# A change to a kernel

A Trainium2 kernel in raw Bass. Each change is traced through the code before it is run; then its result is given, and at the end why.

## The inputs

From the reference program:

~~~python
kernel_name = 'mk_conv_attn_hybrid_d4_conv_nchw512_r4_bdd4ac'
~~~

The reference program's inputs, by name, type and shape:

~~~text
x: float32 [2, 128, 16, 16]
L0_conv_wq: float32 [16, 128]
L0_conv_bq: float32 [16]
L0_conv_wk: float32 [16, 128]
L0_conv_bk: float32 [16]
L0_conv_wv: float32 [128, 128]
L0_conv_bv: float32 [128]
L0_conv_gamma_pos: float32 [1]
L0_conv_gamma_chan: float32 [1]
L0_conv_alpha: float32 [1]
L0_conv_beta: float32 [1]
L1_conv_weight: float32 [128, 128, 3, 3]
L1_conv_bias: float32 [128]
L1_conv_mask_weight: float32 [128]
L1_conv_filter: float32 [128, 1]
L2_attn_W_Q: float32 [128, 128]
L2_attn_b_Q: float32 [128]
L2_attn_W_K: float32 [128, 128]
L2_attn_b_K: float32 [128]
L2_attn_W_V: float32 [128, 128]
L2_attn_b_V: float32 [128]
L2_attn_W_O: float32 [128, 128]
L2_attn_b_O: float32 [128]
L2_ffn_Wr: float32 [8, 128]
L2_ffn_br: float32 [8]
L2_ffn_W1: float32 [8, 128, 256]
L2_ffn_b1: float32 [8, 256]
L2_ffn_W2: float32 [8, 256, 128]
L2_ffn_b2: float32 [8, 128]
L3_attn_l_in_w: float32 [384, 128]
L3_attn_l_in_b: float32 [384]
L3_attn_l_out_w: float32 [128, 128]
L3_attn_l_out_b: float32 [128]
L3_attn_g_in_w: float32 [384, 128]
L3_attn_g_in_b: float32 [384]
L3_attn_g_out_w: float32 [128, 128]
L3_attn_g_out_b: float32 [128]
L3_attn_ffn_w1: float32 [512, 128]
L3_attn_ffn_b1: float32 [512]
L3_attn_ffn_w2: float32 [128, 512]
L3_attn_ffn_b2: float32 [128]
L3_attn_ln1_g: float32 [128]
L3_attn_ln1_b: float32 [128]
L3_attn_ln2_g: float32 [128]
L3_attn_ln2_b: float32 [128]
L3_ffn_gate_w: float32 [128, 16]
L3_ffn_routing_bias: float32 [16]
L3_ffn_w1: float32 [16, 128, 1365]
L3_ffn_w2: float32 [16, 128, 1365]
L3_ffn_w3: float32 [16, 1365, 128]
L3_ffn_sw1: float32 [128, 1365]
L3_ffn_sw2: float32 [128, 1365]
L3_ffn_sw3: float32 [1365, 128]
~~~

## The kernel

This version passes the check below. Parts that the changes do not touch are left out, as marked.

~~~python
from contextlib import ExitStack
import concourse.bass as bass
from concourse import mybir
F32 = mybir.dt.float32
BF16 = mybir.dt.bfloat16
F32R = mybir.dt.float32r
ALU = mybir.AluOpType
ACT = mybir.ActivationFunctionType
AX = mybir.AxisListType
C = 128
B = 2
SIDE = 16
PIX = SIDE * SIDE
N = B * PIX
NT = N // 128
C8 = C // 8
GROUP = 4
HEADS, HD = 8, 16
# ... lines 19 to 21 left out
E3, K3, H3 = 16, 4, 1365
HT = -(-H3 // 128)
H_LAST = H3 - (HT - 1) * 128
H_PAD = HT * 128
# ... lines 26 to 35 left out
GROUPS = [(0, 4), (4, 8), (8, HT)]
# ... lines 37 to 55 left out
    return out, at
CONV_AT, CONV_N = columns(CONV_COLS)
ATT_AT, ATT_N = columns(ATT_COLS)
L3_AT, L3_N = columns(L3_COLS)
ROW_AT, ROW_N = columns(ROWS)
LN_ATT2, LN_FFN2, LN_ATT3, LN_MID3, LN_END3, LN_FFN3 = range(6)
WARM_START = 5
WARM_MASK = 20
# ... lines 64 to 70 stand in the diff
WINDOWS = [(0, 0, 128 - WINDOW), (128 - 2 * WINDOW, 128 - WINDOW, 128 + WINDOW), (128, 128 + WINDOW, PIX)]
EDGE_Q, EDGE_K = 2 * WINDOW, 4 * WINDOW
EDGE = EDGE_Q * HEADS
ROWS4 = 4
HALVES = 2
MAXIMA = [("g", b, t) for b in range(B) for t in range(2)] + [("l", b, None) for b in range(B)]
UNITS = [("g", b, j) for b in range(B) for j in range(2)] + [("l", b, None) for b in range(B)]
# ... lines 78 to 84 left out
    before = [ROWS4 * v + q + 1 for v in range(u) for q in range(ROWS4) if UNIT_BANKS[v][q] == UNIT_BANKS[u][r]]
# ... lines 86 to 88 left out
def build(nc, x_in, conv_w, taps_w, att_w, experts2_w, b2_w, l3_w, rows_w, sw1_in, sw2_in, sw3_in, w1_in, w2_in, w3_in, sorted_rows, out):
    with ExitStack() as ctx:
        sems = {}
        def sem(name):
            if name not in sems:
                sems[name] = ctx.enter_context(nc.semaphore(name))
            return sems[name]
        def sb(name, shape, dt=F32):
            return ctx.enter_context(nc.sbuf_tensor(name, shape, dt))
# ... lines 98 to 102 left out
        def late(phase, shape):
            return room(phase, shape, late_room, LATE)
        def room(phase, shape, place=shared_room, size=ROOM):
            parts, n = shape[0], 1
            for m in shape[1:]:
# ... lines 108 to 112 left out
            letters = "abcd"[:len(shape) - 1]
            if len(letters) == 1:
                return view
            return view.rearrange(f"p ({' '.join(letters)}) -> p {' '.join(letters)}",
                                  **dict(zip(letters, shape[1:])))
        bank = [ctx.enter_context(nc.psum_tensor(f"bank{i}", [128, 512], F32)) for i in range(8)]
# ... lines 119 to 137 left out
        ident = sb("ident", [128, 128])
# ... lines 139 to 141 left out
        ones = sb("ones", [128, 128])
# ... lines 143 to 178 left out
        gvar = sb("gvar", [128, B])
        gr = sb("gr", [128, 4, B])
# ... lines 181 to 196 left out
        t5 = sb("t5", [128, NT, C])
        token_rows = sb("token_rows", [128, NT, ROW_W])
        y = [None if k == LN_END3 else token_rows[:, :, 0:C] if k == LN_FFN3 else sb(f"y{k}", [128, NT, C])
             for k in range(6)]
        yT = [None if k == LN_END3 else sb(f"yT{k}", [128, N]) for k in range(6)]
        lst = sb("lst", [128, NT, 6])
        lmv = sb("lmv", [128, 6, NT, 2])
        lve = sb("lve", [128, 6, NT])
        lsd = sb("lsd", [128, 6, NT])
        lr0 = sb("lr0", [128, 6, NT])
        nothing = sb("nothing", [1, 1])
        eps = sb("eps", [128, 1])
        lra = sb("lra", [128, 2, NT])
        lr = sb("lr", [128, 6, NT])
# ... lines 211 to 292 left out
        w1 = [[sb(f"w1_0{x}", [128, H_PAD]) for x in range(2)], [late("late", [128, H_PAD]) for x in range(2)]]
        w2 = [[sb(f"w2_0{x}", [128, H_PAD]) for x in range(2)], [late("late", [128, H_PAD]) for x in range(2)]]
        w3 = [[sb(f"w3_0{x}", [128, HT, C]) for x in range(2)], [late("late", [128, HT, C]) for x in range(2)]]
        silu = room("mixture", [128, 2, 512])
        hs = room("mixture", [128, 3, N])
        he = room("mixture", [128, 2, HT, SLOTS])
# ... lines 299 to 309 left out
        def _(sp):
# ... lines 311 to 319 left out
            sp.dma_start(sorted_rows.rearrange("k p w -> p k w"), blank[:].unsqueeze(1).broadcast_to([128, STEPS3, ROW_W]))\
                .then_inc(sem("rows_blank"), 16)
            for e in range(STEPS2, E2):
                p = e % STEPS2
                sp.wait_ge(sem("expert2_mm"), CREDIT + e - STEPS2 + 1)
                sp.dma_start(ew2[p][:], experts2_w[e, :, :]).then_inc(sem(f"ew2_in{p}"), 16)
            def load_up(p, x, a1, a2):
# ... lines 327 to 343 stand in the diff
            def is_other(k, x):
                return sp.value_load(plan_int[0:1, 1, x, :, :].rearrange("a i l -> a (i l)")[:, bass.ds(k, 1)],
                                     min_val=0, max_val=1)
            sp.wait_ge(sem("plan_ready"), 1)
            first = [expert(0, x) for x in range(2)]
            for x in range(2):
                load_up(1, x, *up_weights(first[x]))
# ... lines 351 to 355 left out
            sp.wait_ge(sem("sb_mm"), HT)
# ... lines 357 to 359 left out
            def load_rows(p, k):
                sp.wait_ge(sem("spread_ready"), k)
                sp.dma_start(slot_rows[:, p, :], sorted_rows[bass.ds(k, 1), :, :].rearrange("k p w -> (k p) w"))\
                    .then_inc(sem(f"rows_in{p}"), 16)
            def load_step(p, k):
# ... lines 365 to 368 left out
                for x in range(2):
                    with sp.If(other[x] > 0):
                        load_up(p, x, *up_weights(e[x]))
                    with sp.If(other[x] < 1):
                        sp.sem_inc(sem(f"up_in{p}{x}"), 32)
                sp.wait_ge(sem("down_mm"), k + 1)
                sp.sem_inc(sem("down_seen"), 1)
                for x in range(2):
# ... lines 377 to 383 stand in the diff
            with sp.Fori(1, n_pairs) as i:
                load_step(1, 2 * i)
                load_step(0, 2 * i + 1)
            single = sp.value_load(pairs_int[0:1, 1:2], min_val=0, max_val=1)
            with sp.If(single > 0):
                load_step(1, 2 * n_pairs)
            with sp.If(single < 1):
# ... lines 391 to 395 left out
        def _(pool):
# ... lines 397 to 405 left out
            make(nc.gpsimd.memset(ident[:], 0.0))
            make(select(ident[:], [[-1, 128]], 0, 1, ALU.not_equal, 1.0))
            make(nc.gpsimd.memset(eps[:], EPS))
            nc.gpsimd.memset(ones[:], 1.0).then_inc(sem("ident_made"), 1)
# ... lines 410 to 437 left out
            make(nc.gpsimd.tensor_copy(ident_bf[:], ident[:]))
# ... lines 439 to 454 left out
            pool.sem_inc(sem("masks_made"), 1)
            pool.wait_ge(sem("pad_ready"), B)
            for x in range(2):
                make(nc.gpsimd.memset(w1[0][x][:, H3:H_PAD], 0.0))
                make(nc.gpsimd.memset(w2[0][x][:, H3:H_PAD], 0.0))
# ... lines 460 to 464 left out
            pool.sem_inc(sem("values_made"), 1)
            pool.wait_ge(sem("plan_ready"), 1)
            for x in range(2):
                make(nc.gpsimd.memset(w1[1][x][:, H3:H_PAD], 0.0))
                make(nc.gpsimd.memset(w2[1][x][:, H3:H_PAD], 0.0))
            pool.sem_inc(sem("values_made"), 1)
# ... lines 471 to 473 left out
            for t in range(NT):
                for c in range(K3):
                    at = t * K3 + c
                    nc.gpsimd.indirect_dma_start(every_row, bass.IndirectOffsetOnAxis(ap=row_no[:, at:at + 1], axis=0),
                                                 token_rows[:, t, :], None).then_inc(sem("rows_sorted"), 16)
        @block.tensor
        def _(pe):
            mm = nc.tensor.matmul
            tr = nc.tensor.transpose
            def keep_warm(b, products):
                for _ in range(products):
                    mm(bank[b][:, :], ones_bf[:], ones_bf[:].unsqueeze(1).broadcast_to([128, 4, 128]),
                       start=True, stop=True)
            pe.sem_inc(sem("expert2_mm"), CREDIT)
            pe.sem_inc(sem("down_mm"), 1)
            pe.sem_inc(sem("scatter_mm"), 1)
            pe.sem_inc(sem("b3_mm"), len(GROUPS))
            pe.wait_ge(sem("ones_bf_made"), 1)
            keep_warm(7, WARM_START)
# ... lines 493 to 498 left out
            for t in range(NT):
                last = tr(bank[3][:, 128 * t:128 * t + 128], xf[:, 128 * t:128 * t + 128], ident[:])
# ... lines 501 to 519 left out
            for b in range(B):
                keep_warm(7, WARM_ATTEND0[b])
                pe.wait_ge(sem("p0_ready"), 4 * b + 4)
                for j in range(2):
                    for t in range(2):
                        last = tr(bank[b][:, j * PIX + 128 * t:j * PIX + 128 * t + 128],
                                  p0[:, b, t, 128 * j:128 * j + 128], ident[:])
                last.then_inc(sem("p0T_mm"), 1)
            pe.wait_ge(sem("pc_ready"), B)
            for b in range(B):
                last = tr(bank[2][:, C * b:C * b + C], pc[:, b, :], ident[:])
            last.then_inc(sem("pcT_mm"), 1)
            keep_warm(7, WARM_ATTEND0[2])
# ... lines 533 to 540 left out
            keep_warm(4, WARM_GROUP[0])
# ... lines 542 to 544 left out
            keep_warm(4, WARM_GROUP[1])
            pe.wait_ge(sem("moments_ready"), 2)
            mm(bank[1][:, 0:B], group_mean[:], gdev[:], start=True, stop=True).then_inc(sem("group_mm"), 1)
            keep_warm(5, WARM_MASK)
            pe.wait_ge(sem("taps_in"), 16)
            def turn_x2(b):
                pe.wait_ge(sem("x2_ready"), b + 1)
                for t in range(2):
                    last = tr(bank[7 if b else 3][:, 128 * t:128 * t + 128], x2[:, b, 128 * t:128 * t + 128], ident[:])
# ... lines 554 to 564 left out
            def ln_transpose(k, b, spare):
                keep_warm(spare, WARM_NORM[k])
                for t in range(NT):
                    pe.wait_ge(sem("y_ready"), NT * turn_of(k) + t + 1)
                    tr(bank[b + t // 2][:, 128 * (t % 2):128 * (t % 2) + 128], y[k][:, t, :], ident[:]).then_inc(sem("yT_mm"), 1)
                keep_warm(spare, WARM_COPY)
# ... lines 571 to 577 left out
            ln_transpose(LN_ATT2, 4, spare=6)
            pe.wait_ge(sem("att_in"), 16)
            yt = yT[LN_ATT2]
            images_product(bank[0], ca("WK"), LN_ATT2).then_inc(sem("k2_mm"), 1)
            for t in range(NT):
                mm(bank[1][:, 128 * t:128 * t + 128], yt[:, 128 * t:128 * t + 128], ca("WQ"), start=(t == 0),
                   stop=False, skip_group_check=True)
# ... lines 585 to 588 left out
            for t in range(NT):
                pe.wait_ge(sem("kqb_ready"), t // 2 + 1)
                last = mm(bank[1][:, 128 * t:128 * t + 128], kqb[:, t // 2, :], ident[:], start=False,
                          stop=(t == NT - 1), skip_group_check=True)
            last.then_inc(sem("q2_mm"), 1)
            pe.wait_ge(sem("t2_ready"), 1)
            for b in range(B):
                pe.wait_ge(sem("ek_ready"), b + 1)
                for t in range(2):
                    last = tr(bank[3][:, (2 * b + t) * 128:(2 * b + t) * 128 + 128], ek[:, b, 128 * t:128 * t + 128],
                              ident[:])
# ... lines 600 to 609 left out
            for t in range(NT):
                last = tr(bank[3][:, 128 * t:128 * t + 128], eq[:, t, :], ident[:])
# ... lines 612 to 623 left out
            for t in range(NT):
                last = mm(bank[7][:, 128 * t:128 * t + 128],
                          rden2[:, t, :, :].rearrange("p h c -> p (h c)"), ident[:],
# ... lines 627 to 633 left out
            ln_transpose(LN_FFN2, 4, spare=2)
            yt = yT[LN_FFN2]
            for t in range(NT):
                wait_turned(LN_FFN2, t // 2)
# ... lines 638 to 640 left out
            wait_turned(LN_FFN2, B - 1)
# ... lines 642 to 650 left out
            def output2(i, p):
                e = STEPS2 * i + p
                pe.wait_ge(sem("y2_added"), e + 1)
                for half in range(2):
                    pe.wait_ge(sem("h2_ready"), 2 * CREDIT + 2 * e + half + 1)
                    for t in range(NT):
                        last = mm(bank[2 + p % 2][:, 128 * t:128 * t + 128],
# ... lines 658 to 660 left out
                                  skip_group_check=True)
# ... lines 662 to 669 left out
            for t in range(NT):
                last = tr(bank[0][0:E2, 128 * t:128 * t + 128], comb2[:, t, :], ident[:])
# ... lines 672 to 678 left out
            ln_transpose(LN_ATT3, 2, spare=0)
            pe.wait_ge(sem("l3_in"), 16)
            yt = yT[LN_ATT3]
            def weights3(s, n):
                return c3(("g_in", "l_in")[s])[:, C * n:C * n + C]
            def queries_keys(s, halves=range(HALVES)):
                for half in halves:
# ... lines 686 to 688 left out
                    if s == 0 and half == 0:
                        last = images_product(bank[4], weights3(s, 2), LN_ATT3)
# ... lines 691 to 707 left out
            def add_band(to):
                mm(to[:, :], ident_bf[:], band[:].unsqueeze(1).broadcast_to([128, 4, 128]), start=True, stop=False,
                   skip_group_check=True)
            def score(to, s, half, r, one, other, n, first):
                rows4 = slice(32 * r, 32 * r + 32)
                return mm(to, one[s][half][rows4, first[0]:first[0] + 128], other[s][half][rows4, first[1]:first[1] + n],
                          start=(s == 0), stop=True, tile_position=(32 * r, 0), skip_group_check=True)
# ... lines 715 to 740 left out
            def turn_maxima(s, half):
# ... lines 742 to 745 left out
                for t in range(NT):
                    last = tr(bank[5 if s else half][:, 128 * t:128 * t + 128], nmax3[:, t, half, :], ident[:])
# ... lines 748 to 783 left out
            def turn_edges():
                pe.wait_ge(sem("edge3_ready"), B)
                for b in range(B):
                    last = tr(bank[7][0:EDGE_K, 128 + EDGE * b:128 + EDGE * b + EDGE], p_edge[0:EDGE, b, :],
                              ident[0:EDGE, 0:EDGE])
                last.then_inc(sem("edge3_mm"), 1)
            def attend_global(u):
# ... lines 791 to 797 left out
                for a in range(HALVES):
                    for i in range(ROWS4):
                        r = 32 * i
                        last = mm(bank[4 + n][r:r + 32, a * PIX:a * PIX + PIX], vg[:, 2 * b + j, 4 * a + i, :],
                                  p3[:, u % 2, i, PIX * a:PIX * a + PIX], start=(j == 0 and a == 0), stop=(j == 1),
                                  tile_position=(0, r), skip_group_check=True)
# ... lines 804 to 825 left out
            def project(b, s, halves=range(2)):
                to = bank[3 if b else 7][:, 0:PIX]
                for half in halves:
                    pe.wait_ge(sem("ob3_ready"), 2 * s + b + 1 + (half if b and s else 0))
                    for t in range(2):
                        last = mm(to[:, 128 * t:128 * t + 128], ob3[:, b, s, half, 128 * t:128 * t + 128],
                                  c3(("g_out", "l_out")[s])[:, C * half:C * half + C],
                                  start=(s == 0 and t == 0 and half == 0), stop=(s == 1 and t == 1 and half == 1),
                                  skip_group_check=True)
# ... lines 835 to 878 left out
            keep_warm(6, WARM_DIVIDE)
            project(1, 1, halves=(1,))
            ln_transpose(LN_MID3, 5, spare=0)
            for f in range(FT):
                images_product(bank[1 + f], c3("ffn1")[:, 128 * f:128 * f + 128], LN_MID3).then_inc(sem("ff3_mm"), 1)
            for b in range(B):
                for f in range(FT):
                    pe.wait_ge(sem("hf3_ready"), f + 1)
                    for t in range(2):
                        token = b * PIX + 128 * t
                        last = mm(bank[0 if b else 6][:, 128 * t:128 * t + 128], hf3[:, f, token:token + 128],
# ... lines 890 to 895 stand in the diff
                wait_turned(LN_FFN3, t // 2)
                last = mm(bank[4][:, E3 * t:E3 * t + E3], yt[:, 128 * t:128 * t + 128], c3("gate"), start=True, stop=True)
            last.then_inc(sem("route_mm"), 1)
            def shared_up(t):
                if t >= 2:
                    pe.wait_ge(sem("hs_ready"), t - 1)
                if t == 0:
                    pe.wait_ge(sem("up_in00"), 32)
                mm(bank[t % 2][:, :], w1[0][0][:, 128 * t:128 * t + 128], yt[:], start=True, stop=True)\
                    .then_inc(sem("sa_mm"), 1)
                mm(bank[2 + t % 2][:, :], w2[0][0][:, 128 * t:128 * t + 128], yt[:], start=True, stop=True)\
                    .then_inc(sem("sb_mm"), 1)
# ... lines 908 to 914 stand in the diff
            def places():
                pe.wait_ge(sem("chosen_ready"), 1)
                flat = chosen_bf[:].rearrange("p t e -> p (t e)")
                mm(bank[6][:, 0:NT * E3], earlier_bf[:], flat, start=True, stop=False, skip_group_check=True)
                for t in range(NT - 1):
                    mm(bank[6][:, E3 * (t + 1):E3 * NT].rearrange("p (t e) -> p t e", e=E3), ones_bf[:],
                       chosen_bf[:, t, :].unsqueeze(1).broadcast_to([128, NT - 1 - t, E3]),
                       start=False, stop=False, skip_group_check=True)
                for t in range(NT):
                    last = mm(bank[6][:, E3 * NT:E3 * NT + E3], ones_bf[:], chosen_bf[:, t, :],
                              start=False, stop=(t == NT - 1), skip_group_check=True)
# ... lines 926 to 932 left out
            def turn_rows(p, k, uses):
                pe.wait_ge(sem(f"rows_in{p}"), 16 * uses)
                tr(bank[4][:, 0:SLOTS], slot_rows[:, p, 0:C], ident[:]).then_inc(sem("xe_mm"), 1)
            def scatter(p):
                mm(bank[7][:, :], ye_hi[:, p, :], spread[:, p, :], start=False, stop=False, skip_group_check=True)
                return mm(bank[7][:, :], ye_lo[:, p, :], spread[:, p, :], start=False, stop=False, skip_group_check=True)
            for t in range(HT):
# ... lines 940 to 948 stand in the diff
                if t >= 1:
                    shared_down(t - 1).then_inc(sem("shared_down"), 1)
            pe.wait_ge(sem("values_made"), 2)
            pe.wait_ge(sem("first_rows_in"), 2)
            for p in range(2):
                pe.sem_inc(sem(f"rows_in{p}"), 16)
            turn_rows(1, 0, 1)
            shared_down(HT - 1).then_inc(sem("down_mm"), 1)
            def compute(p, k, uses, last_step=False):
                for x in range(2):
                    count = uses + (p == 0 and x == 0)
                    pe.wait_ge(sem(f"up_in{p}{x}"), 32 * count)
                pe.wait_ge(sem("xe_ready"), k + 1)
                for g, (t0, t1) in enumerate(GROUPS):
                    slot = (3 * (1 - p) + g) % 2
                    pe.wait_ge(sem("he_ready"), 3 * k + g + 1)
                    for w, b, name in ((w1, slot, "a3_mm"), (w2, 2 + slot, "b3_mm")):
# ... lines 966 to 970 left out
                                              w[p][x][:, 128 * t + r:128 * t + r + HALF],
                                              xe[:, p, HALF * x:HALF * x + HALF], start=True, stop=True,
                                              tile_position=(0, r))
                        last.then_inc(sem(name), 1)
                if not last_step:
                    turn_rows(1 - p, k + 1, uses + (p == 0))
                pe.wait_ge(sem("ye_ready"), k + 1)
# ... lines 978 to 984 stand in the diff
                            pe.wait_ge(sem("he_ready"), CREDIT + 3 * k + g + 1)
                    m = 128 if t < HT - 1 else H_LAST
                    for x in range(2):
                        r = HALF * x
                        last = mm(bank[5][r:r + HALF, 0:C], he[0:m, p, t, r:r + HALF], w3[p][x][0:m, t, :],
                                  start=(t == 0), stop=(t == HT - 1), tile_position=(0, r))
                last.then_inc(sem("down_mm"), 1)
# ... lines 992 to 1004 left out
        def _(act):
            nc.scalar.dma_start(conv[:], conv_w).then_inc(sem("conv_in"), 16)
            act.wait_ge(sem("ident_made"), 1)
            nc.scalar.activation(nothing[:], ones[0:1, 0:1], ACT.Exp).then_inc(sem("table_loaded"), 1)
            act.wait_ge(sem("table_loaded"), 1)
            act.sem_inc(sem("h2_ready"), 2 * CREDIT)
# ... lines 1011 to 1014 left out
            nc.scalar.activation(q0[:], bank[0][0:C8, :], ACT.Identity, bias=cc("bq")[0:C8, :]).then_inc(sem("q0_ready"), 1)
            act.wait_ge(sem("x0T_mm"), 1)
            copy(x0T[:].rearrange("p t c -> p (t c)"), bank[3][:, :]).then_inc(sem("x0T_ready"), 1)
            for b in range(B):
                act.wait_ge(sem("nmax0_ready"), b + 1)
                for t in range(2):
                    nc.scalar.activation(p0[:, b, t, :], bank[4 + b][:, PIX * t:PIX * t + PIX], ACT.Exp,
                                         bias=nmax0[:, b, t:t + 1], accum_out=sum0[:, b, t:t + 1])\
                        .then_inc(sem("exp0"), 1)
            act.wait_ge(sem("minc_ready"), 1)
            for b in range(B):
                nc.scalar.activation(pc[:, b, :], bank[6][:, C * b:C * b + C], ACT.Exp, bias=minc[:, b:b + 1], scale=-1.0,
                                     accum_out=sumc[:, b:b + 1]).then_inc(sem("expc"), 1)
# ... lines 1028 to 1046 stand in the diff
                    copy(yT[k][:, PIX * half:PIX * half + PIX], bank[b + half][:, 0:PIX])\
                        .then_inc(sem("yT_ready"), 1)
            deviation(LN_ATT2)
            ln_copy(LN_ATT2, 4)
            for b in range(B):
                last = copy(t2[:, 2 * b:2 * b + 2, :].rearrange("p t c -> p (t c)"), bank[7 if b else 3][:, 0:PIX])
            last.then_inc(sem("t2_ready"), 1)
            prepare(ACT.Exp)
            for b in range(B):
                act.wait_ge(sem("knmax_ready"), 1)
                nc.scalar.activation(ek[:, b, :], bank[0][:, PIX * b:PIX * b + PIX], ACT.Exp, bias=knmax[:, b:b + 1],
# ... lines 1058 to 1067 left out
            deviation(LN_FFN2)
            ln_copy(LN_FFN2, 4)
            act.wait_ge(sem("logits_ready"), 1)
            nc.scalar.activation(e2[:], lg2[:], ACT.Exp).then_inc(sem("exps_ready"), 1)
            prepare(ACT.Gelu)
            with act.Fori(0, E2 // STEPS2) as i:
                for p in range(STEPS2):
# ... lines 1075 to 1077 left out
                    for half in range(2):
                        h = 2 * (p % 2) + half
                        act.wait_ge(sem("hidden2_mm"), 2 * e + half + 1)
                        nc.scalar.activation(h2[:, h, :], bank[4 + h][:, :], ACT.Gelu,
                                             bias=ew2[p][:, 4 * C + half:4 * C + half + 1]).then_inc(sem("h2_ready"), 1)
            act.wait_ge(sem("comb2T_mm"), 1)
            copy(comb2T[:], bank[0][0:E2, :]).then_inc(sem("comb2T_ready"), 1)
            deviation(LN_ATT3)
            prepare(ACT.Exp)
            ln_copy(LN_ATT3, 2)
            def queries(s, half):
                act.wait_ge(sem("q3_mm"), 2 * s + half + 1)
                nc.scalar.activation(q3[s][half][:], bank[5 + 2 * half][:, :], ACT.Identity,
                                     bias=c3("gl"[s] + "_bq")[:, half:half + 1]).then_inc(sem("qk3_ready"), 1)
# ... lines 1092 to 1094 left out
            for half in range(HALVES):
                act.wait_ge(sem("k3_mm"), HALVES + half + 1)
                nc.scalar.activation(k3[1][half][:], bank[4 + 2 * half][:, :], ACT.Identity, scale=HD ** -0.5,
                                     bias=key_bias_scaled[:, half:half + 1]).then_inc(sem("qk3_ready"), 1)
                queries(1, half)
            for b in range(B):
                act.wait_ge(sem("edge_max"), 1)
                nc.scalar.activation(p_edge[0:EDGE, b, :], bank[7][0:EDGE, EDGE_K * b:EDGE_K * b + EDGE_K], ACT.Exp,
                                     bias=nmax_edge[0:EDGE, b:b + 1]).then_inc(sem("edge3_ready"), 1)
# ... lines 1104 to 1112 left out
            deviation(LN_MID3)
            ln_copy(LN_MID3, 5)
            for f in range(FT):
                act.wait_ge(sem("ff3_mm"), f + 1)
                nc.scalar.activation(hf3[:, f, :], bank[1 + f][:, :], ACT.Relu, bias=c3("ffn_b1")[:, f:f + 1])\
                    .then_inc(sem("hf3_ready"), 1)
            deviation(LN_END3)
            deviation(LN_FFN3)
            ln_copy(LN_FFN3, 5)
            act.wait_ge(sem("logits_ready"), 2)
            nc.scalar.activation(e3[:], lgm3[:], ACT.Exp).then_inc(sem("exps_ready"), 1)
            for t in range(HT):
# ... lines 1125 to 1149 left out
        def _(dve):
# ... lines 1151 to 1157 left out
            def settle(ins=None):
                if ins is not None:
                    note(ins)
                dve.wait_ge(sem("dve_step"), done[0])
            def flat(x):
                return x.rearrange("p a b -> p (a b)")
            dve.sem_inc(sem("y2_added"), CREDIT)
            dve.sem_inc(sem("he_ready"), CREDIT)
            dve.sem_inc(sem("ye_ready"), 1)
            dve.sem_inc(sem("spread_ready"), 1)
# ... lines 1168 to 1186 left out
            for b in range(B):
                dve.wait_ge(sem("exp0"), 2 * b + 2)
                settle(nc.vector.reciprocal(sum0[:, b, :], sum0[:, b, :]))
# ... lines 1190 to 1193 left out
            settle(nc.vector.reciprocal(sumc[:], sumc[:]))
# ... lines 1195 to 1205 left out
            dve.sem_inc(sem("moments_ready"), 1)
# ... lines 1207 to 1216 left out
            note(nc.vector.tensor_reduce(total[:], sums[:, 0, :, :], AX.X, ALU.add))
            settle(tt(weighted[:].rearrange("p k b h -> p (k b) h"), sums[:].rearrange("p k b h -> p (k b) h"),
                      ramp[:].unsqueeze(1).broadcast_to([128, 2 * B, SIDE]), ALU.mult))
            dve.wait_ge(sem("group_mm"), 2)
            ts(gvar[:], bank[1][:, 0:B], EPS, None, ALU.add).then_inc(sem("gvar_ready"), 1)
            settle(nc.vector.tensor_reduce(moment[:], weighted[:], AX.X, ALU.add))
            note(stt(total[:], gm[:], -float(PIX), total[:], ALU.mult, ALU.add))
# ... lines 1224 to 1236 stand in the diff
            r = gr[:, 2, :]
            note(tt(moment[:], moment[:], r.unsqueeze(1).broadcast_to([128, 2, B]), ALU.mult))
            settle(tt(total[:], total[:], r, ALU.mult))
            settle(ts(total[:], total[:], 1e-9, None, ALU.max))
            settle(nc.vector.reciprocal(total[:], total[:]))
            settle(tt(mu[:], moment[:], total[:].unsqueeze(1).broadcast_to([128, 2, B]), ALU.mult))
            settle(ts(mu[:], mu[:], 1.0, float(SIDE), ALU.max, ALU.min))
# ... lines 1244 to 1262 left out
            def measure(k, src, tiles, gain=None):
# ... lines 1264 to 1266 left out
                for t in tiles:
                    last = nc.vector.bn_aggr(lmv[:, k, t, :], lst[:, t, :])
                if tiles[-1] == NT - 1:
                    last.then_inc(sem("lmv_ready"), 1)
                    dve.wait_ge(sem("lmv_ready"), k + 1)
                    note(ts(lve[:, k, :], lmv[:, k, :, 1], EPS, None, ALU.add))
                else:
                    settle(last)
                if gain is not None:
                    for t in tiles:
                        note(stt(z3[:, t, :], src(t), lmv[:, k, t, 0:1], gain, ALU.subtract, ALU.mult))
            def normalise(k, src, gain=None, shift=None, out=None, measured=0):
# ... lines 1279 to 1285 stand in the diff
                    else:
                        ins = stt((y[k] if out is None else out)[:, t, :], z3[:, t, :], lr[:, k, t:t + 1], shift(t),
                                  ALU.mult, ALU.add)
                    if out is None:
                        ins.then_inc(sem("y_ready"), 1)
                    else:
                        note(ins)
                if out is not None:
# ... lines 1294 to 1298 left out
            measure(LN_ATT2, turned_x2, range(NT // B))
            add_conv(1)
            dve.wait_ge(sem("t2_mm"), B)
            normalise(LN_ATT2, turned_x2, measured=NT // B)
# ... lines 1303 to 1308 left out
            for b in range(B):
                ts(kqb[:, b, :], ones[:], kq[:, b:b + 1], None, ALU.mult).then_inc(sem("kqb_ready"), 1)
# ... lines 1311 to 1333 left out
            settle(nc.vector.reciprocal(rd2[:], bank[4][:, 0:NT * HEADS]))
# ... lines 1335 to 1343 left out
            normalise(LN_FFN2, tiles_of(t3))
            def logits(lg, b, n, bias, m):
                settle(tt(lg[:], bank[b][:, 0:NT * n].rearrange("p (t e) -> p t e", e=n), row(bias, NT), ALU.add))
# ... lines 1347 to 1365 left out
            settle(nc.vector.reciprocal(s2[:], s2[:]))
# ... lines 1367 to 1373 left out
            for part in (spread, ye_hi, ye_lo):
                note(ts(part[:, 0, :], slot_no[:, 0:part.shape[2]], 0.0, None, ALU.mult))
            with dve.Fori(0, E2 // STEPS2) as i:
                for p in range(STEPS2):
# ... lines 1378 to 1380 left out
                    for t in range(NT):
                        last = stt(t4[:, t, :], bank[2 + p % 2][:, 128 * t:128 * t + 128],
                                   comb2[:, t, bass.ds(e, 1)], t4[:, t, :], ALU.mult, ALU.add)
                    last.then_inc(sem("t4_added"), 1)
                    dve.wait_ge(sem("t4_added"), e + 2)
                    dve.sem_inc(sem("y2_added"), 1)
            dve.wait_ge(sem("bias2_mm"), 1)
            settle(tt(flat(t4[:]), bank[1][:, :], flat(t4[:]), ALU.add))
            normalise(LN_ATT3, tiles_of(t4))
            dve.wait_ge(sem("y_ready"), NT * turn_of(LN_ATT3) + NT)
# ... lines 1391 to 1395 left out
            def values(dst, src, side, n):
                bias = row(side + "_bv").rearrange("p (h c) -> p h c", h=HEADS)
                return tt(dst, src.rearrange("p (t h c) -> p t h c", t=n, h=HEADS),
                          bias.unsqueeze(1).broadcast_to([128, n, HEADS, HD]), ALU.add)
# ... lines 1400 to 1435 left out
            def divide(n, part=slice(0, 512)):
# ... lines 1437 to 1443 left out
                settle(nc.vector.reciprocal(rd3[:, 0:cols // 32], by_head[:, :, HD]))
# ... lines 1445 to 1466 left out
            settle(tt(u3[:], y[LN_ATT3][:], row("g_out_b", NT), ALU.add))
# ... lines 1468 to 1473 left out
            measure(LN_MID3, tiles_of(u3), range(NT // B), gain=row("ln1_g"))
            add_attention(1)
            normalise(LN_MID3, tiles_of(u3), gain=row("ln1_g"), shift=lambda t: row("ln1_b"), measured=NT // B)
            dve.wait_ge(sem("y_ready"), NT * turn_of(LN_MID3) + NT)
            settle(tt(u3[:], y[LN_MID3][:], row("ffn_b2", NT), ALU.add))
            note(tt(t4[:], t4[:], row("ln2_b", NT), ALU.add))
            for b in range(B):
# ... lines 1481 to 1483 left out
                if b == 0:
                    measure(LN_END3, tiles_of(u3), range(NT // B), gain=row("ln2_g"))
            normalise(LN_END3, tiles_of(u3), gain=row("ln2_g"), shift=lambda t: t4[:, t, :], out=t5, measured=NT // B)
            normalise(LN_FFN3, tiles_of(t5))
# ... lines 1488 to 1504 left out
            def shared(t):
                dve.wait_ge(sem("sb_mm"), t + 1)
                dve.wait_ge(sem("s_silu"), t + 1)
                if t >= 3:
                    dve.wait_ge(sem("shared_down"), t - 2)
                tt(hs[:, t % 3, :], bank[2 + t % 2][:, :], silu[:, t % 2, :], ALU.mult).then_inc(sem("hs_ready"), 1)
            def weigh():
                dve.wait_ge(sem("exps_ready"), 2)
                settle(nc.vector.tensor_reduce(s3[:], e3[:], AX.X, ALU.add))
                settle(nc.vector.reciprocal(s3[:], s3[:]))
# ... lines 1515 to 1526 left out
            def choose_first(k, x):
                e = dve.value_load(plan_int[0:1, 0, x, 0, k:k + 1], min_val=0, max_val=E3 - 1)
                tt(pick[:, k, :, HALF * x:HALF * x + HALF], slot_no[:, 0:HALF].unsqueeze(1).broadcast_to([128, NT, HALF]),
                   place_of[:, :, bass.ds(e, 1)].broadcast_to([128, NT, HALF]), ALU.is_equal).then_inc(sem("pick_ready"), 1)
# ... lines 1531 to 1568 left out
            def plan_experts():
# ... lines 1570 to 1576 left out
                dve.sem_inc(sem("plan_ready"), 1)
            def count_pairs():
# ... lines 1579 to 1585 left out
                dve.sem_inc(sem("pairs_ready"), 1)
            def copy_tokens(p, k, first=False):
# ... lines 1588 to 1591 left out
                stt(slot_weights[:], slot_rows[:, p, ROW_EXPERT:ROW_EXPERT + K3], slot_expert[:, bass.ds(k, 1)],
# ... lines 1593 to 1613 left out
                    .then_inc(sem("ye_ready"), 1)
            note(nc.vector.memset(plan[:, 1, :, 0:1, :], 0.0))
            choose_experts()
            weigh()
            shared(0)
            rank_experts()
            shared(1)
# ... lines 1621 to 1636 stand in the diff
            copy_tokens(1, 0, first=True)
            n_pairs = dve.value_load(pairs_int[0:1, 0:1], min_val=MIN_PAIRS, max_val=MAX_PAIRS)
            with dve.Fori(0, n_pairs) as i:
                multiply(1, 2 * i)
                multiply(0, 2 * i + 1)
            single = dve.value_load(pairs_int[0:1, 1:2], min_val=0, max_val=1)
            with dve.If(single > 0):
# ... lines 1644 to 1646 left out
def launch_arrays(inputs):
    import numpy as np
    a = {k: np.asarray(v) for k, v in inputs.items()}
    def pack(at, n, parts):
        out = np.zeros((128, n), np.float32)
        for name, (first, count) in at.items():
            v = parts[name]
            out[0:v.shape[0], first:first + count] = v
        return out
    def col(v, n=1):
        return v.reshape(n, -1).T
    def scalar(v):
        return np.broadcast_to(v.reshape(1, 1), (128, 1))
    conv = pack(CONV_AT, CONV_N, {
# ... lines 1661 to 1665 left out
        "filter": a["L1_conv_filter"].reshape(C, 1)})
# ... lines 1667 to 1669 left out
    experts2 = np.concatenate([
        a["L2_ffn_W1"], a["L2_ffn_W2"].reshape(E2, 2, 128, C).transpose(0, 2, 1, 3).reshape(E2, 128, 2 * C),
        a["L2_ffn_b1"].reshape(E2, 2, 128).transpose(0, 2, 1)], axis=2)
    def spread_heads(v):
        out = np.zeros((2, 4, 32, v.shape[1]), np.float32)
        out[:, :, 0:HD, :] = v.reshape(2, 4, HD, v.shape[1])
        return out.reshape(2, 128, v.shape[1]).transpose(1, 0, 2).reshape(128, 2 * v.shape[1])
    def by_halves(v):
        return spread_heads(v).reshape(128, 2, v.shape[1]).transpose(2, 1, 0).reshape(v.shape[1], 2 * 128)
    parts = {"ffn1": a["L3_attn_ffn_w1"].T,
             "ffn2": a["L3_attn_ffn_w2"].T.reshape(FT, 128, C).transpose(1, 0, 2).reshape(128, FT * C),
             "ffn_b1": col(a["L3_attn_ffn_b1"], FT), "gate": a["L3_ffn_gate_w"]}
    for s in "gl":
        w, b = a[f"L3_attn_{s}_in_w"], a[f"L3_attn_{s}_in_b"]
        parts |= {f"{s}_in": np.concatenate([by_halves(w[0:C]), by_halves(w[C:2 * C]), w[2 * C:].T], axis=1),
# ... lines 1685 to 1690 stand in the diff
            "routing_bias": "L3_ffn_routing_bias"}
    return {
        "x": a["x"].reshape(B, C, PIX),
        "conv": conv,
        "taps": a["L1_conv_weight"].transpose(1, 2, 3, 0).reshape(C, 9, C),
        "att": att,
        "experts2": experts2,
        "b2": a["L2_ffn_b2"],
# ... lines 1699 to 1706 stand in the diff
    import concourse.bacc as bacc
    from concourse.bass_utils import run_bass_kernel_spmd
    nc = bacc.Bacc("TRN2", target_bir_lowering=False, num_devices=1)
    arrays = {f"in_{k}": np.ascontiguousarray(v) for k, v in launch_arrays(inputs).items()}
    args = [nc.dram_tensor(k, v.shape, mybir.dt.from_np(v.dtype), kind="ExternalInput").ap() for k, v in arrays.items()]
    out = nc.dram_tensor("out", (B, C, PIX), F32, kind="ExternalOutput").ap()
    sorted_rows = nc.dram_tensor("sorted_rows", (STEPS3, SLOTS, ROW_W), F32, kind="Internal").ap()
    build(nc, *args, sorted_rows, out)
    got = run_bass_kernel_spmd(nc, [arrays], core_ids=[0])
    return got.results[0]["out"].reshape(B, C, SIDE, SIDE)
~~~

## The check

Each version is built for the chip and then run in the instruction-level simulator with its race detector on. The run must end, and the outputs must be finite and agree with the reference within bounds. A version can fail by a data race, a semaphore race, a deadlock, NaN or inf, wrong values, a read of memory that it has not written, or a refusal by the build. The simulator fills memory that was never written with NaN and refuses most reads of bytes that still belong to an earlier tile.

## Change 1, to the kernel above

~~~diff
--- before.py
+++ after.py
@@ -64,7 +64,7 @@
 WARM_ATTEND0 = (6, 2, 3)
 WARM_GROUP = (6, 7)
 WARM_DIVIDE = 4
-WARM_NORM = {LN_ATT2: 10, LN_FFN2: 18, LN_ATT3: 12, LN_MID3: 16, LN_FFN3: 30}
+WARM_NORM = {LN_ATT2: 10, LN_FFN2: 18, LN_ATT3: 12, LN_MID3: 16, LN_END3: 24, LN_FFN3: 1}
 WARM_COPY = 1
 def turn_of(k):
     return k - (k > LN_END3)
@@ -327,17 +327,14 @@
                 sp.dma_start(w1[p][x][:, 0:H3], a1).then_inc(sem(f"up_in{p}{x}"), 16)
                 sp.dma_start(w2[p][x][:, 0:H3], a2).then_inc(sem(f"up_in{p}{x}"), 16)
             def load_down(p, x, a3):
-                full = (HT - 1) * 128
-                sp.dma_start(w3[p][x][:, 0:HT - 1, :], a3[0:full, :].rearrange("(t p) d -> p t d", p=128))\
-                    .then_inc(sem(f"down_in{p}{x}"), 16)
-                sp.dma_start(w3[p][x][0:H_LAST, HT - 1, :], a3[full:H3, :]).then_inc(sem(f"down_in{p}{x}"), 16)
+                sp.dma_start(w3[p][x][:, :, :].rearrange("p t d -> p (t d)"), a3).then_inc(sem(f"down_in{p}{x}"), 16)
             load_up(0, 0, sw1_in, sw2_in)
             load_down(0, 0, sw3_in)
             def up_weights(e):
                 return (w1_in[bass.ds(e, 1), :, :].rearrange("e c h -> c (e h)"),
                         w2_in[bass.ds(e, 1), :, :].rearrange("e c h -> c (e h)"))
             def down_weights(e):
-                return w3_in[bass.ds(e, 1), :, :].rearrange("e h d -> (e h) d")
+                return w3_in[bass.ds(e, 1), :, :].rearrange("e p h -> p (e h)")
             def expert(k, x):
                 return sp.value_load(plan_int[0:1, 0, x, :, :].rearrange("a i l -> a (i l)")[:, bass.ds(k, 1)],
                                      min_val=0, max_val=E3 - 1)
@@ -377,7 +374,7 @@
                     with sp.If(other[x] > 0):
                         load_down(p, x, down_weights(e[x]))
                     with sp.If(other[x] < 1):
-                        sp.sem_inc(sem(f"down_in{p}{x}"), 32)
+                        sp.sem_inc(sem(f"down_in{p}{x}"), 16)
             sp.wait_ge(sem("rows_sorted"), 16 * NT * K3)
             sp.wait_ge(sem("pairs_ready"), 1)
             n_pairs = sp.value_load(pairs_int[0:1, 0:1], min_val=MIN_PAIRS, max_val=MAX_PAIRS)
@@ -890,6 +887,11 @@
                                   c3("ffn2")[:, C * f:C * f + C], start=(f == 0 and t == 0),
                                   stop=(f == FT - 1 and t == 1), skip_group_check=True)
                 last.then_inc(sem("ffn3_mm"), 1)
+            keep_warm(1, WARM_NORM[LN_END3])
+            pe.wait_ge(sem("lmv_ready"), LN_FFN3 + 1)
+            for q in range(NT):
+                mm(bank[7][:, 128 * q:128 * q + 128], t5[:, q, :], ident[:], start=(q == 0), stop=False,
+                   skip_group_check=True)
             ln_transpose(LN_FFN3, 5, spare=1)
             yt = yT[LN_FFN3]
             for t in range(NT):
@@ -908,7 +910,7 @@
             def shared_down(t):
                 m = 128 if t < HT - 1 else H_LAST
                 if t == 0:
-                    pe.wait_ge(sem("down_in00"), 32)
+                    pe.wait_ge(sem("down_in00"), 16)
                 pe.wait_ge(sem("hs_ready"), t + 1)
                 return mm(bank[7][:, :], w3[0][0][0:m, t, :], hs[0:m, t % 3, :], start=False, stop=False,
                           skip_group_check=True)
@@ -940,9 +942,6 @@
                 shared_up(t)
                 if t == 1:
                     places()
-                    for q in range(NT):
-                        mm(bank[7][:, 128 * q:128 * q + 128], t5[:, q, :], ident[:], start=(q == 0), stop=False,
-                           skip_group_check=True)
                 if t == HT - 1:
                     for k in range(2):
                         gather_first(k)
@@ -978,7 +977,7 @@
                 pe.wait_ge(sem("spread_ready"), k + 1)
                 scatter(1 - p).then_inc(sem("scatter_mm"), 1)
                 for x in range(2):
-                    pe.wait_ge(sem(f"down_in{p}{x}"), 32 * (uses + (p == 0 and x == 0)))
+                    pe.wait_ge(sem(f"down_in{p}{x}"), 16 * (uses + (p == 0 and x == 0)))
                 for t in range(HT):
                     for g, (t0, _) in enumerate(GROUPS):
                         if t == t0:
@@ -1028,19 +1027,19 @@
             for b in range(B):
                 act.wait_ge(sem("p0T_mm"), b + 1)
                 copy(p0T[:, b, :, :].rearrange("p t n -> p (t n)"), bank[b][:, :]).then_inc(sem("p0T_ready"), 1)
-            nc.scalar.activation(nothing[:], ones[0:1, 0:1], ACT.Sqrt).then_inc(sem("table_loaded"), 1)
+            nc.scalar.activation(nothing[:], ones[0:1, 0:1], ACT.Abs_reciprocal_sqrt).then_inc(sem("table_loaded"), 1)
             act.wait_ge(sem("table_loaded"), 2)
             act.wait_ge(sem("gvar_ready"), 1)
-            nc.scalar.activation(gr[:, 0, :], gvar[:], ACT.Sqrt).then_inc(sem("gsd_ready"), 1)
+            nc.scalar.activation(gr[:, 0, :], gvar[:], ACT.Abs_reciprocal_sqrt).then_inc(sem("gsd_ready"), 1)
             def prepare(func):
                 nc.scalar.activation(nothing[:], ones[0:1, 0:1], func).then_inc(sem("act_prepared"), 1)
                 prepared[0] += 1
                 act.wait_ge(sem("act_prepared"), prepared[0])
             prepared = [0]
             def deviation(k):
-                prepare(ACT.Sqrt)
+                prepare(ACT.Abs_reciprocal_sqrt)
                 act.wait_ge(sem("lmv_ready"), k + 1)
-                nc.scalar.activation(lsd[:, k, :], lmv[:, k, :, 1], ACT.Sqrt, bias=eps[:]).then_inc(sem("lsd_ready"), 1)
+                nc.scalar.activation(lsd[:, k, :], lmv[:, k, :, 1], ACT.Abs_reciprocal_sqrt, bias=eps[:]).then_inc(sem("lsd_ready"), 1)
             def ln_copy(k, b):
                 for half in range(2):
                     act.wait_ge(sem("yT_mm"), NT * turn_of(k) + 2 * half + 2)
@@ -1224,13 +1223,12 @@
             note(stt(moment[:], gm[:].unsqueeze(1).broadcast_to([128, 2, B]), -float(SIDE * sum(range(SIDE + 1))),
                      moment[:], ALU.mult, ALU.add))
             dve.wait_ge(sem("gsd_ready"), 1)
-            def newton(r, r0, sd, v, tmp):
-                settle(nc.vector.reciprocal(r0, sd))
+            def newton(r, r0, v, tmp):
                 settle(tt(tmp, r0, r0, ALU.mult))
                 settle(stt(tmp, tmp, -0.5, v, ALU.mult, ALU.mult))
                 settle(stt(r, tmp, 1.5, r0, ALU.add, ALU.mult))
             dve.wait_ge(sem("gvar_ready"), 1)
-            newton(gr[:, 2, :], gr[:, 1, :], gr[:, 0, :], gvar[:], gr[:, 3, :])
+            newton(gr[:, 2, :], gr[:, 0, :], gvar[:], gr[:, 3, :])
             for b in range(B):
                 note(ts(gn[:, b, :, :].rearrange("p h w -> p (h w)"), x1[:, b, :], gm[:, b:b + 1], gr[:, 2, b:b + 1],
                         ALU.subtract, ALU.mult))
@@ -1279,7 +1277,7 @@
                 measure(k, src, range(measured, NT), gain)
                 settle()
                 dve.wait_ge(sem("lsd_ready"), k + 1)
-                newton(lr[:, k, :], lr0[:, k, :], lsd[:, k, :], lve[:, k, :], lra[:, k % 2, :])
+                newton(lr[:, k, :], lsd[:, k, :], lve[:, k, :], lra[:, k % 2, :])
                 for t in range(NT):
                     if gain is None:
                         ins = ts(y[k][:, t, :], src(t), lmv[:, k, t, 0:1], lr[:, k, t:t + 1], ALU.subtract, ALU.mult)
@@ -1621,16 +1619,16 @@
             lay_runs()
             shared(2)
             plan_experts()
+            shared(3)
             find_places()
-            shared(3)
+            shared(4)
             find_rows()
-            shared(4)
+            shared(5)
             count_pairs()
             for k in range(2):
                 for x in range(2):
-                    shared(5 + 2 * k + x)
                     choose_first(k, x)
-            shared(9)
+                    shared(6 + 2 * k + x)
             for k in range(2):
                 copy_first(k)
             shared(10)
@@ -1685,6 +1683,10 @@
                   f"{s}_out": spread_heads(a[f"L3_attn_{s}_out_w"].T), f"{s}_bq": spread_heads(b[0:C].reshape(C, 1)),
                   f"{s}_bk": spread_heads(b[C:2 * C].reshape(C, 1))}
     l3 = pack(L3_AT, L3_N, parts)
+    def by_partition(w):
+        tall = np.zeros((w.shape[0], HT * 128, C), np.float32)
+        tall[:, 0:H3, :] = w
+        return tall.reshape(w.shape[0], HT, 128, C).transpose(0, 2, 1, 3).reshape(w.shape[0], 128, HT * C)
     rows = {"bv": "L0_conv_bv", "bV": "L2_attn_b_V", "bO": "L2_attn_b_O", "br": "L2_ffn_br", "g_out_b": "L3_attn_g_out_b",
             "l_out_b": "L3_attn_l_out_b", "ffn_b2": "L3_attn_ffn_b2", "ln1_g": "L3_attn_ln1_g",
             "ln1_b": "L3_attn_ln1_b", "ln2_g": "L3_attn_ln2_g", "ln2_b": "L3_attn_ln2_b",
@@ -1699,8 +1701,8 @@
         "l3": l3,
         "rows": np.concatenate([a[f"L3_attn_{name[0]}_in_b"][2 * C:] if name in ("g_bv", "l_bv") else a[rows[name]]
                                 for name, _ in ROWS]),
-        "sw1": a["L3_ffn_sw1"], "sw2": a["L3_ffn_sw2"], "sw3": a["L3_ffn_sw3"],
-        "w1": a["L3_ffn_w1"], "w2": a["L3_ffn_w2"], "w3": a["L3_ffn_w3"],
+        "sw1": a["L3_ffn_sw1"], "sw2": a["L3_ffn_sw2"], "sw3": by_partition(a["L3_ffn_sw3"][None])[0],
+        "w1": a["L3_ffn_w1"], "w2": a["L3_ffn_w2"], "w3": by_partition(a["L3_ffn_w3"]),
     }
 def kernel(**inputs):
     import numpy as np
~~~

### Trace

**Step 1. The hunks in order.**
- `WARM_NORM` gains `LN_END3: 24`, and `LN_FFN3` drops from 30 to 1.
- `load_down` becomes one DMA over `w3[p][x]` as [128, HT*C], with +16 on `down_in{p}{x}`. `down_weights` becomes `"e p h -> p (e h)"`.
- The `sem_inc` of the skipped expert goes from 32 to 16.
- PE: 24 products on bank 1, a wait `lmv_ready >= LN_FFN3 + 1`, then four `t5` matmuls into bank 7. The same four leave the `t == 1` trip.
- PE waits on `down_in` become 16 and `16 * (...)`.
- ACT: `Sqrt` becomes `Abs_reciprocal_sqrt`, writing `gr[:, 0, :]` and `lsd`.
- DVE: `newton` loses its reciprocal and `sd`; both callers change.
- DVE: `shared(3)`, `shared(4)` and `shared(5)` move among the routing steps.
- Host: `by_partition` relays `sw3` and `w3`.

**Step 2. Shapes and layout of w3.** HT = ceil(1365/128) = 11, H_LAST = 1365 - 1280 = 85, H_PAD = 1408. `by_partition` pads to [E, 1408, 128], reshapes to [E, 11, 128, 128], transposes to [E, 128, 11, 128] and flattens to [E, 128, 1408]. Element (p, t*128 + d) is row t*128 + p, column d. The old rearrange `"(t p) d -> p t d"` put the same row at `w3[p, t, d]`. For `sw3`, `[None]` then `[0]` gives [128, 1408]. For an expert, `bass.ds(e, 1)` gives [1, 128, 1408], hence [128, 1408]. Both sides of the DMA agree, with 128 contiguous rows of 5632 bytes.

The new bytes are partitions 85..127 of tile 10, now zeros. The matmuls read `w3[...][0:m, t, :]` with m = 85 there, so the values are neutral. Could these writes hit something live in the late room for p = 1? The old first DMA already wrote all 128 partitions of tiles 0 to 9, and `w1[1]`, `w2[1]` are filled after `wait_ge(sem("plan_ready"), 1)`. The room's layout and the first `load_down(1, ...)` are in lines left out, so only the printed part can be closed.

**Step 3. down_in counts.** For `down_in00`, the shared load gives 16, matching `wait_ge(sem("down_in00"), 16)`. Its first expert use then brings 32, and the wait in `compute` with p = 0, x = 0, uses = 1 is 16 * 2 = 32. A later trip with uses = n waits 16 * (n + 1), and each trip adds 16 either by DMA or by `sp.sem_inc(..., 16)`. For the other three semaphores the wait is 16 * uses with 16 per use. Can an earlier DMA be in flight when the same semaphore rises again? `load_step` waits `down_mm >= k + 1` before `load_down`, and apart from its starting `sem_inc` PE raises `down_mm` only after its own `down_in` wait. The count per slot is consumed before it is raised again. Lines 351 to 355, 357 to 359 and 391 to 395 are not shown; the printed increments and waits agree.

**Step 4. The moved t5 matmuls: is t5 complete?** `lmv_ready` is raised once per k, only when `tiles[-1] == NT - 1`. MID3 and END3 call `measure` twice, but their first range ends at tile 1 and takes the `else`. With LN_FFN3 = 5, six raises come in order 0..5, so the value 6 means the last `bn_aggr` of FFN3. That instruction depends on the statistics of `t5`, which `normalise(LN_END3, ..., out=t5)` wrote with `note`. The settle that follows would be in lines 1294 to 1298 or 1264 to 1266, which are left out. FFN3's own statistics read those writes, and the printed style settles every such dependency. Only DVE raises this semaphore, so no other increment can meet the wait.

**Step 5. Is bank 7 free then?** Its previous printed user is `project`, `bank[3 if b else 7]` for b = 0. The attention result goes into `u3` before MID3 is normalised, and PE has passed `ln_transpose(LN_MID3, ...)`, which waits on `y_ready` for all four tiles. DVE's earlier reads therefore precede this point. Edge scores in bank 7 were consumed before that. Between the preload and `shared_down(0)`, PE writes banks 5, 6 and 1 in `ln_transpose`, 4 for the gate, 0 to 3 for `shared_up`, and 6 for `places`. None sets `start` in bank 7, so the group opened at q = 0 stays intact: q = 1..3 find clear bits and overwrite, and later products add. The PSUM page states that behaviour per bank and quadrant.

**Step 6. Bank 1 for the 24 products.** The last user is `images_product(bank[1 + 0])`, read by ACT for `hf3[:, 0]`. PE waited on every `hf3_ready >= f + 1` before its ffn2 products, so that read is over. The old 30 products stood at the same place on the same bank.

**Step 7. Can the new PE wait lock?** To reach `lmv_ready = 6` DVE needs `ffn3_mm`, already issued, and `lsd_ready` of END3. ACT reaches `deviation(LN_END3)` after the `hf3` activations, which need only `ff3_mm`. No part depends on PE beyond the wait.

**Step 8. Reciprocal root.** `gvar` is variance plus EPS; `lsd` takes `lmv` plus `eps[:]`. With r0 near 1/sqrt(v): tmp = r0², then -0.5·r0²·v, then (tmp + 1.5)·r0. That is one Newton step, the same three lines as before. DVE reads `gr[:, 0, :]` after `gsd_ready` and `lsd` after `lsd_ready`; `lve` is covered by `settle()`. Is the function fit? The ScalarE page warns of `Rsqrt` and `Reciprocal` accuracy and does not name this one; the Newton step squares a small relative error. Whether the builder and simulator carry it, the Trainium skill does not say. `prepare` precedes each use, and no `Sqrt` remains in the printed lines.

**Step 9. Order of shared() on DVE.** PE trip t: `shared_up(t)` needs `hs_ready >= t - 1`; `shared_down(t - 1)` needs `hs_ready >= t`.
- `shared(3)` needs `sb_mm >= 4` and `shared_down >= 1`. PE's trip 1 has `places()`, which needs `chosen_ready` from `choose_experts`, issued first. `shared_up(2)` and `shared_up(3)` need `hs_ready` 1 and 2, and `shared_down(1)` between them needs 2. It proceeds before `find_places`.
- `shared(6)` needs `shared_down >= 4`, raised in trip 4 with `hs_ready >= 4`.
- `shared(9)` needs `sb_mm >= 10` from trip 9 (`hs_ready >= 8`) and `shared_down >= 7` from trip 7. Neither touches `gather_first`.
- Trip 10: `shared_up(10)` needs `hs_ready >= 9`, given by `shared(8)`. `gather_first` then wants picks, all made before `shared(9)`; `copy_first` follows.
- `shared(10)` needs `shared_down >= 8`, raised in trip 8.

Each index 0..10 still occurs once and ascending, so `hs` and `silu` slots rotate as before. ACT's loop body is left out.

`choose_first(0, 0)` now follows `count_pairs()` directly. `place_of` comes from earlier steps with `find_rows` and `shared` between, and `pairs_ready` is raised after them, so no printed dependence rested on the removed `shared(5)`.

**Step 10. Weighing.** No printed line leads to a failure. The riskiest new access is PE's early read of `t5`, closed by `pe.wait_ge(sem("lmv_ready"), LN_FFN3 + 1)` behind DVE's statistics of `t5`. Residual doubt lies with the new activation function and the hidden `down_in` lines. The forecast is a pass.

Verdict before the run: it passes the check (chance of passing: 83 in 100).

### Result

The version passed the check. It also gave the right result on a Trainium2 chip.

## Why change 1 passed

A near version produced NaN or inf:

~~~text
NonfiniteError: lra has 512 nonfinite elements, 100%
~~~

From that version to this one (the hunks that bear on the fault; 11 others are left out):

~~~diff
--- before.py
+++ after.py
@@ -1029,8 +1028,8 @@
                 act.wait_ge(sem("p0T_mm"), b + 1)
                 copy(p0T[:, b, :, :].rearrange("p t n -> p (t n)"), bank[b][:, :]).then_inc(sem("p0T_ready"), 1)
-            nc.scalar.activation(nothing[:], ones[0:1, 0:1], ACT.Sqrt).then_inc(sem("table_loaded"), 1)
+            nc.scalar.activation(nothing[:], ones[0:1, 0:1], ACT.Abs_reciprocal_sqrt).then_inc(sem("table_loaded"), 1)
             act.wait_ge(sem("table_loaded"), 2)
             act.wait_ge(sem("gvar_ready"), 1)
-            nc.scalar.activation(gr[:, 0, :], gvar[:], ACT.Sqrt).then_inc(sem("gsd_ready"), 1)
+            nc.scalar.activation(gr[:, 0, :], gvar[:], ACT.Abs_reciprocal_sqrt).then_inc(sem("gsd_ready"), 1)
             def prepare(func):
                 nc.scalar.activation(nothing[:], ones[0:1, 0:1], func).then_inc(sem("act_prepared"), 1)
@@ -1225,11 +1224,10 @@
                      moment[:], ALU.mult, ALU.add))
             dve.wait_ge(sem("gsd_ready"), 1)
-            def newton(r, r0, sd, v, tmp):
-                settle(nc.vector.reciprocal(r0, sd))
+            def newton(r, r0, v, tmp):
                 settle(tt(tmp, r0, r0, ALU.mult))
                 settle(stt(tmp, tmp, -0.5, v, ALU.mult, ALU.mult))
                 settle(stt(r, tmp, 1.5, r0, ALU.add, ALU.mult))
             dve.wait_ge(sem("gvar_ready"), 1)
-            newton(gr[:, 2, :], gr[:, 1, :], gr[:, 0, :], gvar[:], gr[:, 3, :])
+            newton(gr[:, 2, :], gr[:, 0, :], gvar[:], gr[:, 3, :])
             for b in range(B):
                 note(ts(gn[:, b, :, :].rearrange("p h w -> p (h w)"), x1[:, b, :], gm[:, b:b + 1], gr[:, 2, b:b + 1],
@@ -1280,5 +1278,5 @@
                 settle()
                 dve.wait_ge(sem("lsd_ready"), k + 1)
-                newton(lr[:, k, :], lr0[:, k, :], lsd[:, k, :], lve[:, k, :], lra[:, k % 2, :])
+                newton(lr[:, k, :], lsd[:, k, :], lve[:, k, :], lra[:, k % 2, :])
                 for t in range(NT):
                     if gain is None:
~~~

The change could most easily have broken where ACT and DVE must agree on what `lsd` holds. `deviation` now writes the reciprocal root there with `ACT.Abs_reciprocal_sqrt`. `newton(lr[:, k, :], lsd[:, k, :], lve[:, k, :], lra[:, k % 2, :])` takes that value as r0 directly, and the line `settle(nc.vector.reciprocal(r0, sd))` is gone. `gsd_ready` carries the same pairing for `gr[:, 0, :]`.

The near version already had the new `deviation`: its lines are not among the printed hunks, which are those that bear on the fault, and with the old `deviation` its `newton` would have been consistent. Its `newton` still inverted `sd`, so r0 was sqrt(v) and the step gave sqrt(v)·(1.5 − 0.5·v²) instead of about 1/sqrt(v). `lra` is the `tmp` of that function, and 512 is 128 partitions times NT = 4, one slot of it. Likely the wrong scale grew from one norm to the next until the square or product overflowed; the message does not name which norm or which instruction.

The near version's group norm still used `ACT.Sqrt` with the reciprocal, which is consistent. The rule, that producer and consumer must hold the same quantity, comes from the code.

The trace in hindsight. Step 8 decided it: it put r0 near 1/sqrt(v) through the three remaining `newton` lines and found no printed `Sqrt` left. One clause of step 8 is wrong: `prepare` does not precede the use that writes `gr[:, 0, :]`, which stands before `def prepare` and has the `table_loaded` activation in front of it instead; the step's conclusion holds. Steps 2, 3, 4 and 9 rested partly on left-out lines: the late room, the first expert's loads, the settle after `t5`, and the bodies of the routing steps. Step 8 left open whether the builder and simulator carry `Abs_reciprocal_sqrt`. The pass settles that, and the chip run gave the right result with it. The pass also found no fault in the `down_in` counts of 16 or the early `t5` products in the simulator; the chip result agrees but does not by itself prove an order.

To carry over. When an activation is swapped for one that returns the reciprocal of the old result, check that each consumer of that buffer drops its own reciprocal in the same change, and that every producer sharing the consumer's function is swapped too.
